# Value projection merged into the query/key projection in the window-attention loop, with an eight-slot ring for the split value rows

A Trainium2 kernel in raw Bass, reviewed for correctness before it was run.

## The reference

~~~python
import numpy as np
import jax
import jax.numpy as jnp
def _softmax(x, axis=-1):
    return jax.nn.softmax(x, axis=axis)
def _gelu(x):
    return jax.nn.gelu(x, approximate=True)
def _silu(x):
    return jax.nn.silu(x)
def _sigmoid(x):
    return jax.nn.sigmoid(x)
def _layernorm(x, axis=-1, eps=1e-05):
    m = jnp.mean(x, axis=axis, keepdims=True)
    v = jnp.var(x, axis=axis, keepdims=True)
    return (x - m) / jnp.sqrt(v + eps)
def _scatter_add(tgt, idx, src, axis=0):
    return tgt.at[idx].add(src)
def _segment_sum(src, seg, n):
    return jax.ops.segment_sum(src, seg, n)
kernel_name = 'mk_conv_seq_d2_conv_nhwc512_r4_3c9ce2'
def setup_inputs(seed: int=0):
    np.random.seed(seed)
    _w = jnp.asarray
    def _rec_inputs():
        import jax
        import jax.numpy as jnp
        _gk = jax.random.key(seed)
        x = -0.000125 + 0.9999 * jax.random.normal(jax.random.fold_in(_gk, 1), (4, 32, 32, 128), jnp.float32)
        return x
    x = _rec_inputs()
    def _L0_conv_setup():
        import jax, jax.numpy as jnp
        import numpy as np
        WS = (8, 8)
        SS = (4, 4)
        DIM = 128
        HEADS = 16
        HD = DIM // HEADS
        D1 = HD // 2 // 2
        D2 = HD // 2 - D1
        EPS = 1e-05
        B, H, W = (4, 32, 32)
        HIDDEN = int(DIM * 4.0)
        def _layer_norm(x, g, b):
            m = jnp.mean(x, -1, keepdims=True)
            v = jnp.mean((x - m) ** 2, -1, keepdims=True)
            return (x - m) * jax.lax.rsqrt(v + EPS) * g + b
        def _rope_tables():
            wh, ww = WS
            inv1 = 10000.0 ** (-(jnp.arange(D1, dtype=jnp.float32) / D1))
            inv2 = 10000.0 ** (-(jnp.arange(D2, dtype=jnp.float32) / D2))
            rows = jnp.arange(wh, dtype=jnp.float32)[:, None] * inv1
            cols = jnp.arange(ww, dtype=jnp.float32)[:, None] * inv2
            sin1 = jnp.broadcast_to(jnp.sin(rows)[:, None, :], (wh, ww, D1))
            cos1 = jnp.broadcast_to(jnp.cos(rows)[:, None, :], (wh, ww, D1))
            sin2 = jnp.broadcast_to(jnp.sin(cols)[None, :, :], (wh, ww, D2))
            cos2 = jnp.broadcast_to(jnp.cos(cols)[None, :, :], (wh, ww, D2))
            return (sin1, cos1, sin2, cos2)
        def _rope2d(t, tabs):
            sin1, cos1, sin2, cos2 = tabs
            x11 = t[..., :D1]
            x21 = t[..., D1:D1 + D2]
            x12 = t[..., D1 + D2:D1 + D2 + D1]
            x22 = t[..., D1 + D2 + D1:]
            return jnp.concatenate([x11 * cos1 - x12 * sin1, x21 * cos2 - x22 * sin2, x12 * cos1 + x11 * sin1, x22 * cos2 + x21 * sin2], axis=-1)
        def _swin_mask():
            wh, ww = WS
            img = np.zeros((H, W), dtype=np.float32)
            cnt = 0
            for hs in (slice(0, -wh), slice(-wh, -SS[0]), slice(-SS[0], None)):
                for ws in (slice(0, -ww), slice(-ww, -SS[1]), slice(-SS[1], None)):
                    img[hs, ws] = cnt
                    cnt += 1
            mw = img.reshape(H // wh, wh, W // ww, ww).transpose(0, 2, 1, 3).reshape(-1, wh * ww)
            diff = mw[:, None, :] - mw[:, :, None]
            return jnp.asarray(np.where(diff != 0, -100.0, 0.0).astype(np.float32))
        key = jax.random.key(seed)
        ks = jax.random.split(key, 14)
        s = 0.02
        return {'x': jax.random.normal(ks[0], (B, H, W, DIM), jnp.float32), 'attn_mask': _swin_mask(), 'norm1_g': jnp.ones((DIM,), jnp.float32), 'norm1_b': jnp.zeros((DIM,), jnp.float32), 'qkv_w': jax.random.normal(ks[1], (3 * DIM, DIM), jnp.float32) * s, 'qkv_b': jnp.zeros((3 * DIM,), jnp.float32), 'proj_w': jax.random.normal(ks[2], (DIM, DIM), jnp.float32) * s, 'proj_b': jnp.zeros((DIM,), jnp.float32), 'norm2_g': jnp.ones((DIM,), jnp.float32), 'norm2_b': jnp.zeros((DIM,), jnp.float32), 'fc1_w': jax.random.normal(ks[3], (2 * HIDDEN, DIM), jnp.float32) * s, 'fc1_b': jnp.zeros((2 * HIDDEN,), jnp.float32), 'fc2_w': jax.random.normal(ks[4], (DIM, HIDDEN), jnp.float32) * s, 'fc2_b': jnp.zeros((DIM,), jnp.float32)}
    _L0_conv_all = _L0_conv_setup()
    _L0_conv_in = {k: v for k, v in _L0_conv_all.items() if k in ('attn_mask', 'norm1_g', 'norm1_b', 'qkv_w', 'qkv_b', 'proj_w', 'proj_b', 'norm2_g', 'norm2_b', 'fc1_w', 'fc1_b', 'fc2_w', 'fc2_b')}
    del _L0_conv_all
    def _L1_conv_setup():
        import jax, jax.numpy as jnp
        import numpy as np
        C = 128
        CQK = C // 8
        key = jax.random.key(seed)
        ks = jax.random.split(key, 8)
        B, H, W = (4, 16, 16)
        inputs = jax.random.normal(ks[0], (B, H, W, C), dtype=jnp.float32)
        Wq = jax.random.normal(ks[1], (C, CQK), dtype=jnp.float32) * (1.0 / np.sqrt(C))
        bq = jnp.zeros((CQK,), dtype=jnp.float32)
        Wk = jax.random.normal(ks[2], (C, CQK), dtype=jnp.float32) * (1.0 / np.sqrt(C))
        bk = jnp.zeros((CQK,), dtype=jnp.float32)
        Wv = jax.random.normal(ks[3], (C, C), dtype=jnp.float32) * (1.0 / np.sqrt(C))
        bv = jnp.zeros((C,), dtype=jnp.float32)
        gamma = jnp.zeros((1,), dtype=jnp.float32) + 0.5
        return {'inputs': inputs, 'Wq': Wq, 'bq': bq, 'Wk': Wk, 'bk': bk, 'Wv': Wv, 'bv': bv, 'gamma': gamma}
    _L1_conv_all = _L1_conv_setup()
    _L1_conv_in = {k: v for k, v in _L1_conv_all.items() if k in ('Wq', 'bq', 'Wk', 'bk', 'Wv', 'bv', 'gamma')}
    del _L1_conv_all
    return {'x': x, 'L0_conv_attn_mask': _L0_conv_in['attn_mask'], 'L0_conv_norm1_g': _L0_conv_in['norm1_g'], 'L0_conv_norm1_b': _L0_conv_in['norm1_b'], 'L0_conv_qkv_w': _L0_conv_in['qkv_w'], 'L0_conv_qkv_b': _L0_conv_in['qkv_b'], 'L0_conv_proj_w': _L0_conv_in['proj_w'], 'L0_conv_proj_b': _L0_conv_in['proj_b'], 'L0_conv_norm2_g': _L0_conv_in['norm2_g'], 'L0_conv_norm2_b': _L0_conv_in['norm2_b'], 'L0_conv_fc1_w': _L0_conv_in['fc1_w'], 'L0_conv_fc1_b': _L0_conv_in['fc1_b'], 'L0_conv_fc2_w': _L0_conv_in['fc2_w'], 'L0_conv_fc2_b': _L0_conv_in['fc2_b'], 'L1_conv_Wq': _L1_conv_in['Wq'], 'L1_conv_bq': _L1_conv_in['bq'], 'L1_conv_Wk': _L1_conv_in['Wk'], 'L1_conv_bk': _L1_conv_in['bk'], 'L1_conv_Wv': _L1_conv_in['Wv'], 'L1_conv_bv': _L1_conv_in['bv'], 'L1_conv_gamma': _L1_conv_in['gamma']}
def reference(x, L0_conv_attn_mask, L0_conv_norm1_g, L0_conv_norm1_b, L0_conv_qkv_w, L0_conv_qkv_b, L0_conv_proj_w, L0_conv_proj_b, L0_conv_norm2_g, L0_conv_norm2_b, L0_conv_fc1_w, L0_conv_fc1_b, L0_conv_fc2_w, L0_conv_fc2_b, L1_conv_Wq, L1_conv_bq, L1_conv_Wk, L1_conv_bk, L1_conv_Wv, L1_conv_bv, L1_conv_gamma):
    import jax
    import jax.numpy as jnp
    def _L0_conv_ref(x, attn_mask, norm1_g, norm1_b, qkv_w, qkv_b, proj_w, proj_b, norm2_g, norm2_b, fc1_w, fc1_b, fc2_w, fc2_b):
        import jax, jax.numpy as jnp
        import numpy as np
        WS = (8, 8)
        SS = (4, 4)
        DIM = 128
        HEADS = 16
        HD = DIM // HEADS
        D1 = HD // 2 // 2
        D2 = HD // 2 - D1
        EPS = 1e-05
        B, H, W = (4, 32, 32)
        HIDDEN = int(DIM * 4.0)
        def _layer_norm(x, g, b):
            m = jnp.mean(x, -1, keepdims=True)
            v = jnp.mean((x - m) ** 2, -1, keepdims=True)
            return (x - m) * jax.lax.rsqrt(v + EPS) * g + b
        def _rope_tables():
            wh, ww = WS
            inv1 = 10000.0 ** (-(jnp.arange(D1, dtype=jnp.float32) / D1))
            inv2 = 10000.0 ** (-(jnp.arange(D2, dtype=jnp.float32) / D2))
            rows = jnp.arange(wh, dtype=jnp.float32)[:, None] * inv1
            cols = jnp.arange(ww, dtype=jnp.float32)[:, None] * inv2
            sin1 = jnp.broadcast_to(jnp.sin(rows)[:, None, :], (wh, ww, D1))
            cos1 = jnp.broadcast_to(jnp.cos(rows)[:, None, :], (wh, ww, D1))
            sin2 = jnp.broadcast_to(jnp.sin(cols)[None, :, :], (wh, ww, D2))
            cos2 = jnp.broadcast_to(jnp.cos(cols)[None, :, :], (wh, ww, D2))
            return (sin1, cos1, sin2, cos2)
        def _rope2d(t, tabs):
            sin1, cos1, sin2, cos2 = tabs
            x11 = t[..., :D1]
            x21 = t[..., D1:D1 + D2]
            x12 = t[..., D1 + D2:D1 + D2 + D1]
            x22 = t[..., D1 + D2 + D1:]
            return jnp.concatenate([x11 * cos1 - x12 * sin1, x21 * cos2 - x22 * sin2, x12 * cos1 + x11 * sin1, x22 * cos2 + x21 * sin2], axis=-1)
        def _swin_mask():
            wh, ww = WS
            img = np.zeros((H, W), dtype=np.float32)
            cnt = 0
            for hs in (slice(0, -wh), slice(-wh, -SS[0]), slice(-SS[0], None)):
                for ws in (slice(0, -ww), slice(-ww, -SS[1]), slice(-SS[1], None)):
                    img[hs, ws] = cnt
                    cnt += 1
            mw = img.reshape(H // wh, wh, W // ww, ww).transpose(0, 2, 1, 3).reshape(-1, wh * ww)
            diff = mw[:, None, :] - mw[:, :, None]
            return jnp.asarray(np.where(diff != 0, -100.0, 0.0).astype(np.float32))
        wh, ww = WS
        N = wh * ww
        nH, nW = (H // wh, W // ww)
        nWin = nH * nW
        B_ = B * nWin
        tabs = _rope_tables()
        shortcut = x
        xn = _layer_norm(x, norm1_g, norm1_b)
        xs = jnp.roll(xn, (-SS[0], -SS[1]), axis=(1, 2))
        xw = xs.reshape(B, nH, wh, nW, ww, DIM).transpose(0, 1, 3, 2, 4, 5).reshape(B_, N, DIM)
        qkv = xw @ qkv_w.T + qkv_b
        qkv = qkv.reshape(B_, N, 3, HEADS, HD).transpose(2, 0, 3, 1, 4)
        q, k, v = (qkv[0], qkv[1], qkv[2])
        q = _rope2d(q.reshape(-1, wh, ww, HD), tabs).reshape(B_, HEADS, N, HD)
        k = _rope2d(k.reshape(-1, wh, ww, HD), tabs).reshape(B_, HEADS, N, HD)
        scale = HD ** (-0.5)
        attn = jnp.einsum('bhnd,bhmd->bhnm', q * scale, k)
        attn = attn.reshape(B, nWin, HEADS, N, N) + attn_mask[None, :, None]
        attn = jax.nn.softmax(attn.reshape(B_, HEADS, N, N), axis=-1)
        out = jnp.einsum('bhnm,bhmd->bhnd', attn, v).transpose(0, 2, 1, 3).reshape(B_, N, DIM)
        out = out @ proj_w.T + proj_b
        out = out.reshape(B, nH, nW, wh, ww, DIM).transpose(0, 1, 3, 2, 4, 5).reshape(B, H, W, DIM)
        out = jnp.roll(out, (SS[0], SS[1]), axis=(1, 2))
        x = shortcut + out
        y = _layer_norm(x, norm2_g, norm2_b)
        h = y @ fc1_w.T + fc1_b
        a, gate = jnp.split(h, 2, axis=-1)
        h = jax.nn.silu(gate) * a
        y = h @ fc2_w.T + fc2_b
        return x + y
    def _L1_conv_ref(inputs, Wq, bq, Wk, bk, Wv, bv, gamma):
        import jax, jax.numpy as jnp
        import numpy as np
        C = 128
        CQK = C // 8
        B, H, W, Cc = inputs.shape
        N = H * W
        f = jnp.einsum('bhwc,cd->bhwd', inputs, Wq) + bq
        g = jnp.einsum('bhwc,cd->bhwd', inputs, Wk) + bk
        h = jnp.einsum('bhwc,cd->bhwd', inputs, Wv) + bv
        f = f.reshape(B, N, -1)
        g = g.reshape(B, N, -1)
        h = h.reshape(B, N, -1)
        s = jnp.einsum('bnd,bmd->bnm', f, g)
        beta = jax.nn.softmax(s, axis=-1)
        o = jnp.einsum('bnm,bmc->bnc', beta, h)
        o = o.reshape(B, H, W, Cc)
        return gamma * o + inputs
    def _gn(v, G=32, eps=1e-05):
        B_, H_, W_, C_ = v.shape
        g = v.reshape(B_, H_, W_, G, C_ // G)
        m = jnp.mean(g, axis=(1, 2, 4), keepdims=True)
        s = jnp.var(g, axis=(1, 2, 4), keepdims=True)
        return ((g - m) / jnp.sqrt(s + eps)).reshape(v.shape)
    def _ln_c(v, eps=1e-06):
        m = jnp.mean(v, axis=-1, keepdims=True)
        s = jnp.var(v, axis=-1, keepdims=True)
        return (v - m) / jnp.sqrt(s + eps)
    def _ln_t(v, eps=1e-05):
        m = jnp.mean(v, axis=-1, keepdims=True)
        s = jnp.var(v, axis=-1, keepdims=True)
        return (v - m) / jnp.sqrt(s + eps)
    def _to_tokens(v):
        B_, H_, W_, C_ = v.shape
        return v.reshape(B_, H_ * W_, C_)
    def _from_tokens(t, like):
        return t.reshape(like.shape)
    x = _L0_conv_ref(x, L0_conv_attn_mask, L0_conv_norm1_g, L0_conv_norm1_b, L0_conv_qkv_w, L0_conv_qkv_b, L0_conv_proj_w, L0_conv_proj_b, L0_conv_norm2_g, L0_conv_norm2_b, L0_conv_fc1_w, L0_conv_fc1_b, L0_conv_fc2_w, L0_conv_fc2_b)
    x = _L1_conv_ref(x, L1_conv_Wq, L1_conv_bq, L1_conv_Wk, L1_conv_bk, L1_conv_Wv, L1_conv_bv, L1_conv_gamma)
    return x
_drawn_inputs = setup_inputs
def setup_inputs(seed=0):
    import zlib
    import numpy as np
    out = dict(_drawn_inputs(seed))
    spreads = {'L0_conv_norm1_g': (1.0, 0.6),
     'L0_conv_norm1_b': (0.0, 0.8),
     'L0_conv_qkv_b': (0.0, 0.1),
     'L0_conv_proj_b': (0.0, 0.1),
     'L0_conv_norm2_g': (1.0, 0.6),
     'L0_conv_norm2_b': (0.0, 0.8),
     'L0_conv_fc1_b': (0.0, 0.758),
     'L0_conv_fc2_b': (0.0, 0.1),
     'L1_conv_bq': (0.0, 0.1),
     'L1_conv_bk': (0.0, 2.0),
     'L1_conv_bv': (0.0, 0.271)}
    factors = {'L0_conv_qkv_w': 4.637, 'L0_conv_fc1_w': 2.988, 'L0_conv_fc2_w': 2.933}
    for name, (base, spread) in spreads.items():
        noise = np.random.default_rng([zlib.crc32(name.encode()), seed]).standard_normal(out[name].shape)
        drawn = base * np.exp(spread * noise) if base else spread * noise
        out[name] = jnp.asarray(drawn.astype(out[name].dtype))
    for name, factor in factors.items():
        out[name] = (out[name] * factor).astype(out[name].dtype)
    return out
~~~

## The kernel before

This version passed the check below.

Parts that the change does not touch are left out, as marked.

~~~python
from contextlib import ExitStack
import concourse.bass as bass
import numpy as np
from concourse import mybir
F32 = mybir.dt.float32
F16 = mybir.dt.float16
BF16 = mybir.dt.bfloat16
ALU = mybir.AluOpType
ACT = mybir.ActivationFunctionType
AX = mybir.AxisListType
B, H, W, DIM = 4, 32, 32, 128
WIN, SHIFT = 8, 4
HEADS, HD = 16, 8
NWIN = (H // WIN) * (W // WIN)
WTOK = WIN * WIN
WPAIRS = NWIN // 2
PAIRS = WPAIRS * B
TOK = B * H * W
CHUNK = 512
CHUNKS = TOK // CHUNK
TPC = CHUNK // 128
HIDDEN = 4 * DIM
HBLK = HIDDEN // 128
SPLIT = HBLK - 1
CQK = DIM // 8
NB = H * W
BT = NB // 128
EPS = 1e-5
WSCALE = 64.0
MSCALE = 256.0
VSCALE = 16.0
ROWS = 32
HP = HEADS // 2
MAXROW = 3 * HD
BUFS = 4
def at(start, size):
    return bass.ds(start, size)
def build(nc, t):
    ctx = ExitStack()
    with ctx:
        def sb(name, shape, dt=F32):
            return ctx.enter_context(nc.sbuf_tensor(name, shape, dt))
        def sem(name):
            return ctx.enter_context(nc.semaphore(name))
# ... lines 45 to 52 left out
        sel33 = sb("sel33", [33, 128], F16)
        rope = sb("rope", [128, 2, 2, HD])
        ident = sb("ident", [128, 128])
        ident16 = sb("ident16", [128, 128], F16)
# ... lines 57 to 76 left out
        mask_any = sb("mask_any", [128, 1])
        x_all = sb("x_all", [128, PAIRS, DIM])
        a_all = sb("a_all", [128, PAIRS, 2, HP, HD])
        ah = sb("ah", [128, 2, TPC, 128], F16)
        al = sb("al", [128, 2, TPC, 128], F16)
# ... lines 82 to 86 left out
        veps2 = sb("veps2", [128, 2, TPC])
        rstd2 = sb("rstd2", [128, 2, TPC])
        nmean2 = sb("nmean2", [128, 2, TPC])
        nmr2 = sb("nmr2", [128, 2, TPC])
        yn = sb("yn", [128, 2, CHUNK])
        y_t = sb("y_t", [128, 2, 2, CHUNK], F16)
        wait_here = sb("wait_here", [128, 1])
        warm2 = sb("warm2", [128, 1])
        until_mlp = ExitStack()
        mask_f = until_mlp.enter_context(nc.sbuf_tensor("mask_f", [128, 2, WPAIRS, WTOK], F32))
        mask16 = until_mlp.enter_context(nc.sbuf_tensor("mask16", [128, 3, 2, WPAIRS, WTOK], BF16))
        xn_all = until_mlp.enter_context(nc.sbuf_tensor("xn_all", [128, PAIRS, 2, 128], F16))
        v_hi = until_mlp.enter_context(nc.sbuf_tensor("v_hi", [128, 2, HP, 2, 2, HD + 1], F16))
        v_lo = until_mlp.enter_context(nc.sbuf_tensor("v_lo", [128, 2, HP, 2, 2, HD + 1], F16))
        q_rows = until_mlp.enter_context(nc.sbuf_tensor("q_rows", [128, BUFS, HEADS, ROWS], F16))
        k_rows = until_mlp.enter_context(nc.sbuf_tensor("k_rows", [128, 2, HEADS, ROWS], F16))
        k_t = until_mlp.enter_context(nc.sbuf_tensor("k_t", [128, BUFS, 4, 4, 128], F16))
        ps = ctx.enter_context(nc.psum_tensor("ps", [128, 8, 512], F32))
        const_loaded = sem("const_loaded")
        ln_loaded = sem("ln_loaded")
        turn_loaded = sem("turn_loaded")
        gains_loaded = sem("gains_loaded")
        qkv_loaded = sem("qkv_loaded")
        mask_loaded = sem("mask_loaded")
        attn_loaded = sem("attn_loaded")
        rest_loaded = sem("rest_loaded")
# ... lines 113 to 136 left out
        fc2_w_scaled = sem("fc2_w_scaled")
        fc2_w_hi = sem("fc2_w_hi")
        fc2_w_lo = sem("fc2_w_lo")
        ident_scaled = sem("ident_scaled")
        ln_stats = sem("ln_stats")
        ln_pool = sem("ln_pool")
        ln_rstd = sem("ln_rstd")
        ln_norm = sem("ln_norm")
        ln_hi = sem("ln_hi")
        ln_turned = sem("ln_turned")
        ln_ready = sem("ln_ready")
        qk_done = sem("qk_done")
        v_done = sem("v_done")
        rope_done = sem("rope_done")
        vhi_done = sem("vhi_done")
        vlo_done = sem("vlo_done")
        r_done = sem("r_done")
        hi_done = sem("hi_done")
        lo_done = sem("lo_done")
        t1_done = sem("t1_done")
        qt_ready = sem("qt_ready")
        kz_ready = [sem(f"kz_ready{u}") for u in range(2)]
        s_done = sem("s_done")
        max_done = sem("max_done")
        mhi_done = sem("mhi_done")
        mlo_done = sem("mlo_done")
        t2_done = sem("t2_done")
        q2_ready = sem("q2_ready")
        st_done = sem("st_done")
        exp_done = sem("exp_done")
        phi_done = sem("phi_done")
        plo_done = sem("plo_done")
        pv_done = sem("pv_done")
        rec_done = sem("rec_done")
        norm_done = sem("norm_done")
        def wait(eng, s, value):
            if not isinstance(value, int) or value > 0:
                eng.wait_ge(s, value)
        block = ctx.enter_context(nc.Block())
        REST = ((fc1_w, "fc1_w"), (fc1_b, "fc1_b"), (fc2_w, "fc2_w"), (proj_b, "proj_b"),
                (cols, "cols"), (fg_w, "fg_w"), (fg_b, "fg_b"), (wv, "wv"), (bv, "bv"))
        REST_LOADS = 16 * len(REST)
# ... lines 179 to 202 left out
        PRJ_BANK, YT_BANK, OUT_BANK = 5, 0, 7
        GATE_BANK, UP_BANK = (1, 2), (3, 6)
        FIRST_BANK, FIRST_CHUNK = 4, 3
# ... lines 206 to 213 left out
        def mlp_pool(pool):
# ... lines 215 to 223 left out
            def low_of_a(c, u):
                pool.wait_ge(a_hi, c + 1)
                wait(pool, a_turned, c - 1)
                pool.tensor_tensor(al[:, u].rearrange("p t d -> p (t d)"),
                                   a_all[:, at(c * TPC, TPC)].rearrange("p t e h d -> p (t e h d)"),
                                   ah[:, u].rearrange("p t d -> p (t d)"), ALU.subtract).then_inc(a_lo, 1)
            def residual(c, u):
                pool.wait_ge(rest_loaded, REST_LOADS)
# ... lines 232 to 234 left out
            def low_of_h(b, k):
                pool.wait_ge(hh_done, b * SPLIT + k + 1)
                wait(pool, h_used, b * HBLK)
                pool.tensor_tensor(hl[:, k, :], hid[:, k, :], hh[:, k, :], ALU.subtract).then_inc(hl_done, 1)
            def body(c, u):
                if in_range(c, 0):
# ... lines 241 to 256 left out
            def early(left):
# ... lines 258 to 261 left out
                if left == 4:
                    pool.wait_ge(fc1_w_hi, 1)
                    pool.tensor_tensor(fc1_w16[:, 1, :], w_scaled[:], fc1_w16[:, 0, :], ALU.subtract).then_inc(fc1_w_lo, 1)
                    low_of_a(1, 1)
                    rstd_of(0, 0)
                if left == 1:
                    residual(1, 1)
                if left == 0:
                    pool.wait_ge(fc2_w_hi, 1)
                    pool.tensor_tensor(fc2_w16[:, 1], fc2_ws[:, 0:SPLIT], fc2_w16[:, 0], ALU.subtract).then_inc(fc2_w_lo, 1)
            def pads():
                for k, (rows, value) in enumerate(((mh[:], 0.0), (mconst[:], 0.0), (mconst[0:2], 1.0),
# ... lines 274 to 276 left out
                    wait(pool, pads_set, k)
                    pool.memset(rows, value).then_inc(pads_set, 1)
                pool.wait_ge(pads_set, PADS)
            return body, early
        def mlp_pe(pe):
# ... lines 282 to 291 left out
            def fc2(b, k):
# ... lines 293 to 298 left out
                else:
# ... lines 300 to 303 left out
                    last.then_inc(h_used, 1)
            def project(c, u):
                pe.wait_ge(at_ready, c + 1)
                wait(pe, x1_ready, c)
# ... lines 308 to 362 left out
            def body(c, u):
                v = 1 - u
                if in_range(c, 0):
                    project(c, u)
                if in_range(c, 1):
                    for k in range(HBLK - 1):
# ... lines 369 to 381 left out
                    fc2(c - 1, SPLIT)
                    fc2(c - 1, 1)
                if in_range(c, 0):
                    turn_y(c, u)
                if in_range(c, 1):
                    fc2(c - 1, 2)
                    for k in range(TPC):
                        last = pe.matmul(ps[:, OUT_BANK, 128 * k:128 * k + 128], x1[:, v, k, :], ident_s[:],
                                         start=False, stop=True, skip_group_check=True)
                    last.then_inc(mlp_done, 1)
            def early(left):
                if left == 5:
                    pe.wait_ge(rope_done, PAIRS)
                    turn_a_waits(0)
                    turn_a(0, 0)
                if left == 4:
                    pe.wait_ge(qt_ready, PAIRS)
                    pe.wait_ge(proj_w_lo, 1)
                    project(0, 0)
                if left == 3:
                    bias()
                if left == 2:
                    pe.wait_ge(fc1_b_ready, 1)
                    turn_a_waits(1)
                    turn_a(1, 1)
                    pe.wait_ge(mlo_done, PAIRS)
                    turn_y(0, 0)
                if left == 1:
                    pe.wait_ge(exp_done, PAIRS)
                    pe.wait_ge(fc1_w_lo, 1)
                    fc1(0, 0, 0)
# ... lines 413 to 543 left out
        def mlp_act(act):
# ... lines 545 to 553 left out
            def high_of_a(c, u):
                act.wait_ge(norm_done, min(c * TPC + TPC, PAIRS) if isinstance(c, int) else PAIRS)
                wait(act, a_turned, c - 1)
                wait(act, a_lo, c - 1)
# ... lines 558 to 626 left out
        with ExitStack() as st:
            def tmp(name, shape, dt=F32):
                return st.enter_context(nc.sbuf_tensor(name, shape, dt))
# ... lines 630 to 636 left out
            xn = tmp("xn", [128, 4, CHUNK])
            mrest = tmp("mrest", [128, 2, WPAIRS, WTOK])
            ta = tmp("ta", [128, 2, 2, HEADS, HD])
            tb = tmp("tb", [128, 2, 2, HEADS, HD])
            rot = tmp("rot", [128, 2, 2, HEADS, HD])
            qk_t = tmp("qk_t", [128, 2, 2, 4, 128], F16)
            q_t2 = tmp("q_t2", [128, 2, 4, 128], F16)
            e_buf = tmp("e_buf", [128, 2, HEADS, WTOK])
            p_hi = tmp("p_hi", [128, 2, HEADS, WTOK], F16)
            p_lo = tmp("p_lo", [128, 2, HEADS, WTOK], F16)
            rec = tmp("rec", [128, 2, HP, 2])
            S_BANK, ST_BANK, QKV_BANK, T1_BANK, T2_BANK, PV_BANK = 0, 2, 4, 5, 6, 7
            qkv_ps = ps[:, QKV_BANK, :]
            mx_ps = ps[:, S_BANK, 0:HEADS]
            v_ps = ps[:, T2_BANK, 256:256 + DIM]
            t1_ps = ps[:, T1_BANK, :].bitcast(F16).rearrange("p (a c q) -> p a c q", a=2, c=4)
            t2_ps = ps[:, T2_BANK, 0:256].bitcast(F16).rearrange("p (c q) -> p c q", c=4)
            pv_ps = ps[:, PV_BANK, 0:HP * 4 * (HD + 1)].rearrange("p (h e r d) -> p h e r d", h=HP, e=2, r=2)
            FIRST, LAST = -2, PAIRS + 2
            LOOP_FROM, LOOP_TO = 12, PAIRS - 4
            LN_BANK = (PV_BANK, ST_BANK) + (T1_BANK,) * (CHUNKS - 2)
            LN_STEP = {2 * c - 3: c for c in range(2, CHUNKS)}
            def ln_chunk(n, first=0):
                return LN_STEP.get(n - first) if isinstance(n, int) else None
            def nothing(left):
                pass
            def first_steps(body):
                for n in range(FIRST, 0):
                    body(n, n // 2, n % WPAIRS)
            def other_steps(eng, body, mlp_early):
                for n in range(0, LOOP_FROM):
                    body(n, n // 2, n % WPAIRS)
                with eng.Fori(0, (LOOP_TO - LOOP_FROM) // WPAIRS) as it:
                    for k in range(LOOP_FROM, LOOP_FROM + WPAIRS):
                        body(it * WPAIRS + k, it * (WPAIRS // 2) + k // 2, k % WPAIRS)
                for n in range(LOOP_TO, LAST + 1):
                    body(n, n // 2, n % WPAIRS)
                    mlp_early(LAST - n)
            def steps(eng, body, mlp_early):
                first_steps(body)
                other_steps(eng, body, mlp_early)
            def at_step(n, step):
                return isinstance(n, int) and n == step
            def valid(n, lag):
                return not isinstance(n, int) or 0 <= n - lag < PAIRS
            ATTN = ((sel33, "sel33"), (rope, "rope"), (identb, "identb"), (proj_w, "proj_w"))
            @block.sync
# ... lines 684 to 704 left out
            def pe_pairs(pe):
# ... lines 706 to 722 left out
                pe.wait_ge(rows_set, 3)
                def project(out, i, cols):
                    for n, (xs, ws) in enumerate(((0, 0), (0, 1), (1, 0))):
                        pe.matmul(out, xn_all[:, at(i, 1), xs, :].rearrange("p a q -> p (a q)"),
                                  qkv_w16[:, ws, cols], start=(n == 0), stop=False, skip_group_check=True)
                    return pe.matmul(out, sel33[:], qkv_b16[:, cols], start=False, stop=True,
                                     skip_group_check=True)
                def masked(bank, w, side, parts):
                    for part in range(parts):
                        for b in range(2):
                            mm = mask16[:, part, side, w:w + 1, :].broadcast_to([128, 8, WTOK])
                            pe.matmul(ps[:, bank + b, :].rearrange("p (h k) -> p h k", h=8), identb[:], mm,
                                      start=(part == 0), stop=False, skip_group_check=True)
                def scores(queries, keys, w, parts):
                    masked(S_BANK, w, 0, parts)
                    for c in range(4):
                        for e in range(2):
                            rows = slice(64 * e, 64 * e + 64)
                            last = pe.matmul(
                                ps[rows, S_BANK + c // 2, 256 * (c % 2):256 * (c % 2) + 256]
# ... lines 743 to 745 left out
                def scores_turned(keys, queries, w, parts):
                    masked(ST_BANK, w, 1, parts)
                    for h in range(HEADS):
                        for e in range(2):
                            rows = slice(64 * e, 64 * e + 64)
                            last = pe.matmul(ps[rows, ST_BANK + h // 8, WTOK * (h % 8):WTOK * (h % 8) + WTOK],
                                             keys[:, h % 4, h // 4, rows], queries[:, h // 4, rows],
                                             start=False, stop=True, skip_group_check=True)
                    return last
                def turn(out, rows):
                    for c in range(4):
                        last = pe.transpose(out[:, c, :], rows[:, 4 * c:4 * c + 4, :].rearrange("p h r -> p (h r)"),
                                            ident16[:])
                    return last
                def body(n, it, w, parts):
                    r = w % BUFS
                    u = r % 2
                    v = 1 - u
                    if valid(n, -2):
                        wait(pe, rope_done, n + 2)
                        pe.wait_ge(ln_ready, (n + 2) // TPC + 1 if isinstance(n, int) and n < LOOP_FROM else CHUNKS)
                        project(qkv_ps[:, 0:2 * DIM], n + 2, slice(0, 2 * DIM)).then_inc(qk_done, 1)
                    if at_step(n, -2):
                        pe.wait_ge(mask_top, 1)
                        pe.matmul(ps[0:1, T1_BANK, 0:1], mask_max[:], ln_const[:, 2, 0:1], start=True,
                                  stop=True).then_inc(mask_summed, 1)
                    if at_step(n, -1):
                        pe.wait_ge(mask_known, 1)
                        rest.append(pe.value_load(mask_any[0:1, 0:1].bitcast(mybir.dt.int32)))
                    if valid(n, -1):
                        wait(pe, lo_done, n + 2)
                        wait(pe, qt_ready, n + 1)
                        if ln_chunk(n, 1):
                            pe.wait_ge(ln_ready, ln_chunk(n, 1) + 1)
                        turn(t1_ps[:, 0], q_rows[:, (r + 1) % BUFS])
                        turn(t1_ps[:, 1], k_rows[:, v]).then_inc(t1_done, 1)
                    if valid(n, 0):
                        pe.wait_ge(kz_ready[u], it * 64 + 64)
                        wait(pe, mlo_done, n)
                        scores(qk_t[:, u, 0], k_t[:, r], w, parts).then_inc(s_done, 1)
                    if ln_chunk(n):
                        pe.wait_ge(qt_ready, n + 2)
                        ln_turn(ln_chunk(n))
                    if valid(n, 1):
                        wait(pe, q2_ready, n)
                        wait(pe, exp_done, n - 1)
                        if at_step(n, 1):
                            pe.wait_ge(ln_ready, 2)
                        scores_turned(k_t[:, (r - 1) % BUFS], q_t2[:, v], (w - 1) % WPAIRS, parts).then_inc(st_done, 1)
                    if valid(n, 3):
                        wait(pe, plo_done, n - 2)
                        wait(pe, norm_done, n - 3)
                        for hp in range(HP):
                            out = pv_ps[:, hp].rearrange("p e r d -> p (e r d)")
                            for k, (p, vals) in enumerate(((p_hi, v_hi), (p_hi, v_lo), (p_lo, v_hi))):
                                last = pe.matmul(out, p[:, v, 2 * hp:2 * hp + 2, :].rearrange("p h q -> p (h q)"),
                                                 vals[:, v, hp].rearrange("p e r d -> p (e r d)"),
                                                 start=(k == 0 and hp == 0), stop=(k == 2), skip_group_check=True)
                        last.then_inc(pv_done, 1)
                    if valid(n, 1):
                        wait(pe, vlo_done, n - 1)
                        wait(pe, q2_ready, n)
                        project(v_ps, n - 1, slice(2 * DIM, 3 * DIM)).then_inc(v_done, 1)
                    if valid(n, 0):
                        wait(pe, mlo_done, n + 1)
                        wait(pe, q2_ready, n)
                        turn(t2_ps, q_rows[:, r]).then_inc(t2_done, 1)
                    if at_step(n, -2):
                        ln_turn(1)
                rest = []
                first_steps(lambda n, it, r: body(n, it, r, 1))
                def other_pairs(parts):
                    pe.wait_ge(mask_lo if parts > 1 else mask_hi, 1)
                    other_steps(pe, lambda n, it, r: body(n, it, r, parts), mlp_pe(pe)[1])
                return rest[0], other_pairs
            @block.vector
            def _(dve):
# ... lines 823 to 842 left out
                def ln_lo_of(c):
                    dve.wait_ge(ln_hi, c + 1)
                    dve.tensor_tensor(xn_all[:, TPC * c:TPC * c + TPC, 1, :],
                                      ps[:, LN_BANK[c], :].rearrange("p (t q) -> p t q", t=TPC),
                                      xn_all[:, TPC * c:TPC * c + TPC, 0, :], ALU.subtract).then_inc(ln_ready, 1)
                ln_stats_of(0)
                dve.wait_ge(gains_loaded, 16)
# ... lines 850 to 858 left out
                dve.scalar_tensor_tensor(out=qkv_b16[32:33, :], in0=b_sum[32:33, :], scalar=WSCALE,
                                         in1=qkv_b16[32:33, :], op0=ALU.mult, op1=ALU.subtract).then_inc(qkv_b_ready, 1)
                ln_lo_of(0)
                dve.wait_ge(mask_loaded, 16)
# ... lines 863 to 866 left out
                def body(n, it, w):
                    r = w % BUFS
                    u = r % 2
                    v = 1 - u
                    if valid(n, -2):
                        dve.wait_ge(qk_done, n + 3)
                        wait(dve, r_done, n + 1)
                        x = qkv_ps[:, 0:2 * DIM].rearrange("p (a h d) -> p a h d", a=2, h=HEADS)
                        for dst, k in ((ta, 0), (tb, 1)):
                            last = dve.tensor_tensor(dst[:, u], x,
                                                     rope[:, k].unsqueeze(2).broadcast_to([128, 2, HEADS, HD]), ALU.mult)
                        last.then_inc(rope_done, 1)
                    if at_step(n, -2):
                        dve.wait_ge(mask_summed, 1)
                        dve.tensor_copy(mask_any[0:1, :], ps[0:1, T1_BANK, 0:1]).then_inc(mask_known, 1)
                    if at_step(n, -1):
                        ln_lo_of(1)
                        ln_stats_of(2)
                    if valid(n, -1):
                        dve.wait_ge(t1_done, n + 2)
                        dve.tensor_copy(qk_t[:, v], t1_ps).then_inc(qt_ready, 1)
                    if at_step(n, -1):
                        ln_stats_of(3)
                    if valid(n, 2):
                        dve.wait_ge(vhi_done, n - 1)
                        for e in range(2):
                            rows = slice(64 * e, 64 * e + 64)
                            last = dve.tensor_tensor(
                                v_lo[rows, u, :, e, :, 0:HD], v_ps[rows, :].rearrange("p (h r d) -> p h r d", r=2, d=HD),
                                v_hi[rows, u, :, e, :, 0:HD], ALU.subtract)
                        last.then_inc(vlo_done, 1)
                    if valid(n, 0):
                        dve.wait_ge(s_done, n + 1)
                        dve.tensor_reduce(mx_ps, ps[:, S_BANK:S_BANK + 2, :].rearrange("p b (h k) -> p (b h) k", h=8),
                                          AX.X, ALU.max).then_inc(max_done, 1)
                        dve.wait_ge(max_done, n + 1)
                        hi = q_rows[:, r, :, MAXROW]
                        lo = q_rows[:, r, :, MAXROW + 1]
                        dve.tensor_scalar(hi, mx_ps, -1.0 / MSCALE, None, ALU.mult).then_inc(mhi_done, 1)
                        dve.wait_ge(mhi_done, n + 1)
                        dve.scalar_tensor_tensor(out=lo, in0=mx_ps, scalar=-1.0 / MSCALE, in1=hi,
                                                 op0=ALU.mult, op1=ALU.subtract).then_inc(mlo_done, 1)
                    if ln_chunk(n):
                        ln_lo_of(ln_chunk(n))
                    if at_step(n, 0) or at_step(n, 1):
                        ln_stats_of(4 + 2 * n)
                        ln_stats_of(5 + 2 * n)
                    if valid(n, 3):
                        i = n - 3
                        dve.wait_ge(pv_done, n - 2)
                        dve.reciprocal(rec[:, v], pv_ps[:, :, :, 0, HD]).then_inc(rec_done, 1)
                        dve.wait_ge(rec_done, n - 2)
                        for r in range(2):
                            rows = slice(64 * r, 64 * r + 64)
                            last = dve.tensor_tensor(
                                a_all[rows, at(i, 1)].rearrange("p a e h d -> p h (a e) d"),
                                pv_ps[rows, :, :, r, 0:HD],
                                rec[rows, v].unsqueeze(3).broadcast_to([64, HP, 2, HD]), ALU.mult)
                        last.then_inc(norm_done, 1)
                steps(dve, body, mlp_dve(dve)[1])
            @block.scalar
            def _(act):
# ... lines 929 to 934 left out
                for dst, name in ATTN:
                    act.dma_start(dst[:], t[name]).then_inc(attn_loaded, 16)
                def copy(out, in_):
                    return act.activation(out, in_, ACT.Copy)
                def ln_hi_of(c):
                    act.wait_ge(ln_turned, c + 1)
                    copy(xn_all[:, TPC * c:TPC * c + TPC, 0, :],
                         ps[:, LN_BANK[c], :].rearrange("p (t q) -> p t q", t=TPC)).then_inc(ln_hi, 1)
                def ln_norm_of(c, tiles=range(TPC)):
# ... lines 944 to 951 left out
                act.wait_ge(rows_set, 3)
                act.activation(warm[:], v_hi[:, 0, 0, 0, 0, 0:1], ACT.Exp)
                act.wait_ge(gains_ready, 1)
                act.wait_ge(qkv_loaded, 32)
                act.activation(w_scaled[:, 0:3 * DIM], qkv_w[:], ACT.Identity, bias=0.0, scale=gains[:, 0:1])\
                    .then_inc(qkv_w_scaled, 1)
                act.wait_ge(qkv_w_scaled, 1)
                copy(qkv_w16[:, 0, :], w_scaled[:, 0:3 * DIM]).then_inc(qkv_w_hi, 1)
                ln_hi_of(0)
                ln_norm_of(1)
                def body(n, it, w):
                    r = w % BUFS
                    u = r % 2
                    v = 1 - u
                    if isinstance(n, int):
                        mlp_act(act)[2](LAST - n)
                    if valid(n, -2):
                        act.wait_ge(r_done, n + 3)
                        copy(q_rows[:, (r + 2) % BUFS, :, 0:16].rearrange("p h (r d) -> p h r d", r=2),
                             rot[:, u, 0].unsqueeze(2).broadcast_to([128, HEADS, 2, HD]))
                        wait(act, t1_done, n + 1)
                        copy(k_rows[:, u].rearrange("p h (r d) -> p h r d", d=HD)[:, :, 0:3:2, :],
                             rot[:, u, 1].unsqueeze(2).broadcast_to([128, HEADS, 2, HD])).then_inc(hi_done, 1)
                    if at_step(n, -2):
                        ln_hi_of(1)
                    if at_step(n, -1):
                        act.wait_ge(qt_ready, 1)
                        act.wait_ge(keys_set, 1)
                        for j in (2, 3):
                            rows = slice(ROWS * j, ROWS * j + ROWS)
                            act.dma_start(k_t[rows, 0, j], qk_t[rows, 0, 1]).then_inc(kz_ready[0], 16)
                        act.wait_ge(mask_loaded, 16)
                        copy(mask16[:, 0], mask_f[:]).then_inc(mask_hi, 1)
                        ln_norm_of(2)
                    if at_step(n, 0):
# ... lines 987 to 989 left out
                        act.wait_ge(proj_w_scaled, 1)
                        copy(proj_w16[:, 0, :], proj_ws[:]).then_inc(proj_w_hi, 1)
                    if ln_chunk(n):
                        ln_hi_of(ln_chunk(n))
                    if valid(n, 1):
                        act.wait_ge(st_done, n)
                        wait(act, plo_done, n - 2)
                        act.activation(e_buf[:, v], ps[:, ST_BANK:ST_BANK + 2, :].rearrange("p b (h q) -> p (b h) q", h=8),
                                       ACT.Exp).then_inc(exp_done, 1)
                    if valid(n, 0):
                        act.wait_ge(t2_done, n + 1)
                        copy(q_t2[:, u], t2_ps).then_inc(q2_ready, 1)
                    if valid(n, 1):
                        act.wait_ge(v_done, n)
                        wait(act, pv_done, n - 2)
                        for e in range(2):
                            rows = slice(64 * e, 64 * e + 64)
                            last = copy(v_hi[rows, v, :, e, :, 0:HD],
                                        v_ps[rows, :].rearrange("p (h r d) -> p h r d", r=2, d=HD))
                        last.then_inc(vhi_done, 1)
                        act.wait_ge(exp_done, n)
                        copy(p_hi[:, v], e_buf[:, v]).then_inc(phi_done, 1)
                    if at_step(n, 0):
                        mlp_act(act)[3]()
                    for ahead in (1, 2):
                        c = ln_chunk(n, -ahead)
                        if c and c > 3:
                            ln_norm_of(c, range(2 * (2 - ahead), 2 * (2 - ahead) + 2))
                steps(act, body, mlp_act(act)[1])
            @block.gpsimd
            def _(pool):
                for k, (part, value) in enumerate(((v_hi[:], 0.0), (v_lo[:], 0.0),
                                                   (v_hi[0:64, :, :, 0, :, HD:HD + 1], WSCALE),
                                                   (v_hi[64:128, :, :, 1, :, HD:HD + 1], WSCALE))):
                    if k >= 1:
                        pool.wait_ge(v_set, k)
                    pool.memset(part, value).then_inc(v_set, 1)
                pool.wait_ge(v_set, 4)
                pool.memset(k_t[:, 0:2].bitcast(F32), 0.0).then_inc(keys_set, 1)
                pool.wait_ge(ln_loaded, 16)
                def ln_rstd_of(c):
                    pool.wait_ge(ln_stats, 2 * c + 2)
                    pool.tensor_tensor(veps[:, c, :], mv[:, c, :, 1], ln_const[:, 1, :], ALU.add).then_inc(ln_pool, 1)
                    pool.tensor_tensor(nmean[:, c, :], mv[:, c, :, 0], ln_const[:, 2, :], ALU.mult).then_inc(ln_pool, 1)
# ... lines 1034 to 1039 left out
                pool.wait_ge(qkv_w_hi, 1)
                pool.tensor_tensor(qkv_w16[:, 1, :], w_scaled[:, 0:3 * DIM], qkv_w16[:, 0, :], ALU.subtract)\
                    .then_inc(qkv_w_lo, 1)
                pool.wait_ge(rows_set, 3)
                def body(n, it, w):
                    r = w % BUFS
                    u = r % 2
                    k = (r + 2) % BUFS
                    if valid(n, -2):
                        pool.wait_ge(rope_done, n + 3)
                        wait(pool, lo_done, n + 2)
                        pool.tensor_tensor(
# ... lines 1052 to 1054 left out
                            .then_inc(r_done, 1)
                    if valid(n, 2):
                        pool.wait_ge(phi_done, n - 1)
                        pool.tensor_tensor(p_lo[:, u], e_buf[:, u], p_hi[:, u], ALU.subtract).then_inc(plo_done, 1)
                    if valid(n, -2):
                        pool.wait_ge(hi_done, n + 3)
                        pool.tensor_tensor(q_rows[:, k, :, 16:24], rot[:, u, 0], q_rows[:, k, :, 0:8], ALU.subtract)
                        pool.memset(q_rows[:, k, :, MAXROW:MAXROW + 2], 0.0)
                        pool.tensor_tensor(k_rows[:, u, :, 8:16], rot[:, u, 1], k_rows[:, u, :, 0:8], ALU.subtract)\
                            .then_inc(lo_done, 1)
                    if at_step(n, -1):
# ... lines 1066 to 1127 left out
        E_BUFS, H_BUFS, LAG, AHEAD = 3, 4, 2, 9
        TILES = B * BT
        PADS = 8
# ... lines 1131 to 1179 left out
        def rows_of(dve, b, h):
# ... lines 1181 to 1184 left out
            dve.scalar_tensor_tensor(out=xr[:, b % 3, 512 * h:512 * h + 512], in0=ps[:, fg_bank(b, h), :],
                                     scalar=fg_b[:, 0:1], in1=fgh[:, count % 2, :], op0=ALU.add,
                                     op1=ALU.subtract).then_inc(fg_ready, 1)
        def low_values(dve, b, h):
            dve.wait_ge(v4_hi, 2 * b + h + 1)
            dve.scalar_tensor_tensor(out=val[:, b % 2, 1, 4 * h:4 * h + 4, 0:DIM],
                                     in0=ps[:, v_bank(b, h), :].rearrange("p (n d) -> p n d", n=4),
                                     scalar=VSCALE, in1=val[:, b % 2, 0, 4 * h:4 * h + 4, 0:DIM],
                                     op0=ALU.mult, op1=ALU.subtract).then_inc(v4_ready, 1)
        def maxima_turned(dve, b, bank):
            dve.wait_ge(mt_done, b + 1)
# ... lines 1196 to 1217 left out
        def pe_mlp(pe):
            body, early, bias = mlp_pe(pe)
            pe.wait_ge(fc2_w_lo, 1)
            pe.wait_ge(ident_scaled, 1)
            pe.wait_ge(vlo_done, PAIRS)
            mlp_steps(pe, body)
        @block.vector
# ... lines 1225 to 1239 left out
        def other_half(eng, b, h, side):
            eng.wait_ge(fg_ready, fg_count(b, h))
            part = slice(512 * h, 512 * h + 512)
            rows, other = slice(64 * side, 64 * side + 64), slice(64 - 64 * side, 128 - 64 * side)
            eng.dma_start(yr[rows, b % 3, part], xr[other, b % 3, part]).then_inc(y_ready[b % 3], 16)
        def maxima_of_step(T):
            if T == 0:
# ... lines 1247 to 1254 left out
        def pe_last(pe):
# ... lines 1256 to 1284 left out
            def values(T):
# ... lines 1286 to 1288 left out
                pe.wait_ge(eh_done, T + 1)
                def term(j, i, n, weights, part, first, last):
                    return pe.matmul(pv4[:, j, i, 0:DIM + 1], weights[:, T % H_BUFS, 128 * n:128 * n + 128],
                                     val[:, b % 2, part, m, 0:DIM + 1], start=first, stop=last,
# ... lines 1293 to 1364 left out
        def _(dve):
# ... lines 1366 to 1414 left out
            for T in range(TILES + LAG):
# ... lines 1416 to 1429 left out
                if b < B:
                    if by_vector(T):
                        dve.wait_ge(eh_done, T + 1)
                        wait(dve, pv4_done, T - H_BUFS + 1)
                        dve.tensor_tensor(el[:, T % H_BUFS, :], e4[:, T % E_BUFS, :], eh[:, T % H_BUFS, :],
                                          ALU.subtract).then_inc(el_last, 1)
                if n == 1 and b >= 1:
                    for j in range(3):
# ... lines 1438 to 1453 left out
        def _(pool):
            for T in range(TILES):
                if not by_vector(T):
                    pool.wait_ge(eh_done, T + 1)
                    wait(pool, pv4_done, T - H_BUFS + 1)
                    pool.tensor_tensor(el[:, T % H_BUFS, :], e4[:, T % E_BUFS, :], eh[:, T % H_BUFS, :],
                                       ALU.subtract).then_inc(el_done, 1)
        @block.sync
        def _(sp):
# ... lines 1463 to 1497 left out
def kernel(**inputs):
# ... lines 1499 to 1518 left out
    data = {
# ... lines 1520 to 1535 left out
        "fg_w": np.concatenate([np.tile(L1("Wq"), (1, 4)), np.tile(L1("Wk"), (1, 4))], 1),
        "fg_b": np.stack([np.concatenate([np.tile(L1("bq"), 4), np.tile(L1("bk"), 4)]), low], 1),
# ... lines 1538 to 1543 left out
    for name, v in data.items():
        v = np.ascontiguousarray(v)
        arrays["in_" + name] = v
        t[name] = nc.dram_tensor("in_" + name, v.shape, mybir.dt.from_np(v.dtype), kind="ExternalInput").ap()
    t["out"] = nc.dram_tensor("out", (B, NB, DIM), F32, kind="ExternalOutput").ap()
# ... lines 1549 to 1553 left out
~~~

## The change

The kernel now projects queries, keys and values of a window pair in one 384-column matmul group into the QKV bank, instead of a separate value projection three steps later in the T2 bank. ScalarE and VectorE split the values into their high and low fp16 halves in the same step as the rotary multiply. The halves wait in `WPAIRS` slots until the pair's PV product. This gives TensorE fewer, wider matmuls, frees a quarter of the T2 bank and takes the value copies out of the exp/`p_hi` part of the ScalarE step.

~~~diff
--- before.py
+++ after.py
@@ -95,10 +95,12 @@
         until_mlp = ExitStack()
         mask_f = until_mlp.enter_context(nc.sbuf_tensor("mask_f", [128, 2, WPAIRS, WTOK], F32))
         mask16 = until_mlp.enter_context(nc.sbuf_tensor("mask16", [128, 3, 2, WPAIRS, WTOK], BF16))
         xn_all = until_mlp.enter_context(nc.sbuf_tensor("xn_all", [128, PAIRS, 2, 128], F16))
-        v_hi = until_mlp.enter_context(nc.sbuf_tensor("v_hi", [128, 2, HP, 2, 2, HD + 1], F16))
-        v_lo = until_mlp.enter_context(nc.sbuf_tensor("v_lo", [128, 2, HP, 2, 2, HD + 1], F16))
+        v_hi_flat = until_mlp.enter_context(nc.sbuf_tensor("v_hi", [128, WPAIRS * HP * 4 * (HD + 1)], F16))
+        v_hi = v_hi_flat[:].rearrange("p (n h e r d) -> p n h e r d", n=WPAIRS, h=HP, e=2, r=2)
+        v_lo_flat = until_mlp.enter_context(nc.sbuf_tensor("v_lo", [128, WPAIRS * HP * 4 * (HD + 1)], F16))
+        v_lo = v_lo_flat[:].rearrange("p (n h e r d) -> p n h e r d", n=WPAIRS, h=HP, e=2, r=2)
         q_rows = until_mlp.enter_context(nc.sbuf_tensor("q_rows", [128, BUFS, HEADS, ROWS], F16))
         k_rows = until_mlp.enter_context(nc.sbuf_tensor("k_rows", [128, 2, HEADS, ROWS], F16))
         k_t = until_mlp.enter_context(nc.sbuf_tensor("k_t", [128, BUFS, 4, 4, 128], F16))
         ps = ctx.enter_context(nc.psum_tensor("ps", [128, 8, 512], F32))
@@ -145,9 +147,8 @@
         ln_hi = sem("ln_hi")
         ln_turned = sem("ln_turned")
         ln_ready = sem("ln_ready")
         qk_done = sem("qk_done")
-        v_done = sem("v_done")
         rope_done = sem("rope_done")
         vhi_done = sem("vhi_done")
         vlo_done = sem("vlo_done")
         r_done = sem("r_done")
@@ -390,9 +391,9 @@
                                          start=False, stop=True, skip_group_check=True)
                     last.then_inc(mlp_done, 1)
             def early(left):
                 if left == 5:
-                    pe.wait_ge(rope_done, PAIRS)
+                    pe.wait_ge(vlo_done, PAIRS)
                     turn_a_waits(0)
                     turn_a(0, 0)
                 if left == 4:
                     pe.wait_ge(qt_ready, PAIRS)
@@ -647,9 +648,9 @@
             rec = tmp("rec", [128, 2, HP, 2])
             S_BANK, ST_BANK, QKV_BANK, T1_BANK, T2_BANK, PV_BANK = 0, 2, 4, 5, 6, 7
             qkv_ps = ps[:, QKV_BANK, :]
             mx_ps = ps[:, S_BANK, 0:HEADS]
-            v_ps = ps[:, T2_BANK, 256:256 + DIM]
+            v_ps = ps[:, QKV_BANK, 2 * DIM:3 * DIM]
             t1_ps = ps[:, T1_BANK, :].bitcast(F16).rearrange("p (a c q) -> p a c q", a=2, c=4)
             t2_ps = ps[:, T2_BANK, 0:256].bitcast(F16).rearrange("p (c q) -> p c q", c=4)
             pv_ps = ps[:, PV_BANK, 0:HP * 4 * (HD + 1)].rearrange("p (h e r d) -> p h e r d", h=HP, e=2, r=2)
             FIRST, LAST = -2, PAIRS + 2
@@ -763,9 +764,10 @@
                     v = 1 - u
                     if valid(n, -2):
                         wait(pe, rope_done, n + 2)
                         pe.wait_ge(ln_ready, (n + 2) // TPC + 1 if isinstance(n, int) and n < LOOP_FROM else CHUNKS)
-                        project(qkv_ps[:, 0:2 * DIM], n + 2, slice(0, 2 * DIM)).then_inc(qk_done, 1)
+                        wait(pe, vlo_done, n + 2)
+                        project(qkv_ps[:, 0:3 * DIM], n + 2, slice(0, 3 * DIM)).then_inc(qk_done, 1)
                     if at_step(n, -2):
                         pe.wait_ge(mask_top, 1)
                         pe.matmul(ps[0:1, T1_BANK, 0:1], mask_max[:], ln_const[:, 2, 0:1], start=True,
                                   stop=True).then_inc(mask_summed, 1)
@@ -798,15 +800,11 @@
                         for hp in range(HP):
                             out = pv_ps[:, hp].rearrange("p e r d -> p (e r d)")
                             for k, (p, vals) in enumerate(((p_hi, v_hi), (p_hi, v_lo), (p_lo, v_hi))):
                                 last = pe.matmul(out, p[:, v, 2 * hp:2 * hp + 2, :].rearrange("p h q -> p (h q)"),
-                                                 vals[:, v, hp].rearrange("p e r d -> p (e r d)"),
+                                                 vals[:, (w - 3) % WPAIRS, hp].rearrange("p e r d -> p (e r d)"),
                                                  start=(k == 0 and hp == 0), stop=(k == 2), skip_group_check=True)
                         last.then_inc(pv_done, 1)
-                    if valid(n, 1):
-                        wait(pe, vlo_done, n - 1)
-                        wait(pe, q2_ready, n)
-                        project(v_ps, n - 1, slice(2 * DIM, 3 * DIM)).then_inc(v_done, 1)
                     if valid(n, 0):
                         wait(pe, mlo_done, n + 1)
                         wait(pe, q2_ready, n)
                         turn(t2_ps, q_rows[:, r]).then_inc(t2_done, 1)
@@ -886,15 +884,16 @@
                         dve.wait_ge(t1_done, n + 2)
                         dve.tensor_copy(qk_t[:, v], t1_ps).then_inc(qt_ready, 1)
                     if at_step(n, -1):
                         ln_stats_of(3)
-                    if valid(n, 2):
-                        dve.wait_ge(vhi_done, n - 1)
+                    if valid(n, -2):
+                        dve.wait_ge(vhi_done, n + 3)
                         for e in range(2):
                             rows = slice(64 * e, 64 * e + 64)
                             last = dve.tensor_tensor(
-                                v_lo[rows, u, :, e, :, 0:HD], v_ps[rows, :].rearrange("p (h r d) -> p h r d", r=2, d=HD),
-                                v_hi[rows, u, :, e, :, 0:HD], ALU.subtract)
+                                v_lo[rows, (w + 2) % WPAIRS, :, e, :, 0:HD],
+                                v_ps[rows, :].rearrange("p (h r d) -> p h r d", r=2, d=HD),
+                                v_hi[rows, (w + 2) % WPAIRS, :, e, :, 0:HD], ALU.subtract)
                         last.then_inc(vlo_done, 1)
                     if valid(n, 0):
                         dve.wait_ge(s_done, n + 1)
                         dve.tensor_reduce(mx_ps, ps[:, S_BANK:S_BANK + 2, :].rearrange("p b (h k) -> p (b h) k", h=8),
@@ -965,8 +964,15 @@
                     v = 1 - u
                     if isinstance(n, int):
                         mlp_act(act)[2](LAST - n)
                     if valid(n, -2):
+                        act.wait_ge(rope_done, n + 3)
+                        wait(act, pv_done, n - 5)
+                        for e in range(2):
+                            rows = slice(64 * e, 64 * e + 64)
+                            last = copy(v_hi[rows, (w + 2) % WPAIRS, :, e, :, 0:HD],
+                                        v_ps[rows, :].rearrange("p (h r d) -> p h r d", r=2, d=HD))
+                        last.then_inc(vhi_done, 1)
                         act.wait_ge(r_done, n + 3)
                         copy(q_rows[:, (r + 2) % BUFS, :, 0:16].rearrange("p h (r d) -> p h r d", r=2),
                              rot[:, u, 0].unsqueeze(2).broadcast_to([128, HEADS, 2, HD]))
                         wait(act, t1_done, n + 1)
@@ -999,15 +1005,8 @@
                     if valid(n, 0):
                         act.wait_ge(t2_done, n + 1)
                         copy(q_t2[:, u], t2_ps).then_inc(q2_ready, 1)
                     if valid(n, 1):
-                        act.wait_ge(v_done, n)
-                        wait(act, pv_done, n - 2)
-                        for e in range(2):
-                            rows = slice(64 * e, 64 * e + 64)
-                            last = copy(v_hi[rows, v, :, e, :, 0:HD],
-                                        v_ps[rows, :].rearrange("p (h r d) -> p h r d", r=2, d=HD))
-                        last.then_inc(vhi_done, 1)
                         act.wait_ge(exp_done, n)
                         copy(p_hi[:, v], e_buf[:, v]).then_inc(phi_done, 1)
                     if at_step(n, 0):
                         mlp_act(act)[3]()
@@ -1017,9 +1016,9 @@
                             ln_norm_of(c, range(2 * (2 - ahead), 2 * (2 - ahead) + 2))
                 steps(act, body, mlp_act(act)[1])
             @block.gpsimd
             def _(pool):
-                for k, (part, value) in enumerate(((v_hi[:], 0.0), (v_lo[:], 0.0),
+                for k, (part, value) in enumerate(((v_hi_flat[:].bitcast(F32), 0.0), (v_lo_flat[:].bitcast(F32), 0.0),
                                                    (v_hi[0:64, :, :, 0, :, HD:HD + 1], WSCALE),
                                                    (v_hi[64:128, :, :, 1, :, HD:HD + 1], WSCALE))):
                     if k >= 1:
                         pool.wait_ge(v_set, k)
~~~

## The check

The check is the build for the chip, then a run in the instruction-level simulator with its race detector on. The run must end, and the outputs must be finite and agree with the reference within bounds. The ways it can end:

A. it passes
B. a data race: two accesses to the same memory (SBUF, PSUM or DRAM) that nothing orders, a PSUM bank conflict among them
C. a semaphore race: a wait that different increments can meet, or an increment or clear that is not ordered with a wait and can change what the wait sees
D. deadlock or hang: instructions wait on each other for ever, whether the build finds the cycle, the simulator stops, or the run times out
E. NaN or inf turns up in an output or on the way
F. wrong values: finite, but they differ from the reference by more than the check allows
G. a read of memory that was never written or still holds another tile's data, or an access out of bounds
H. the build refuses the kernel: no space, an operand or instruction that the hardware rules do not allow, or a check of the builder such as low-precision accumulation
I. the chip stops the program with an error

## The review, before the run

Constants: `PAIRS` = 32, `WPAIRS` = 8, steps n = -2..34, loop over 12..27.

**QKV bank.** TensorE writes pair n+2 and increments `qk_done`. VectorE reads it for rope (`rope_done`). ScalarE reads `v_ps` after `act.wait_ge(rope_done, n + 3)`, and VectorE reads it again after `dve.wait_ge(vhi_done, n + 3)`. The next write waits `wait(pe, vlo_done, n + 2)`. Reads are serial, so no two engines share the bank. `early(5)`, after step 29, now waits `vlo_done` 32. Safe.

**Projection shape.** 384 fp32 columns fit one bank. One `start` opens the group and the other matmuls accumulate. Safe.

**v_hi / v_lo ring.** Slot (w+2)%8 takes pair n+2 and last held pair n-6. `wait(act, pv_done, n - 5)` means pair n-6 is finished. `v_lo` is ordered through `vhi_done`. PV reads slot (w-3)%8 for pair n-3, already covered by the projection's `vlo_done` wait. Pair 31 is covered by the `early(5)` wait. Negative n gives w = 6, 7, hence slots 0, 1. Safe.

**Initialisation.** 2304 fp16 values per partition bitcast evenly to 1152 fp32. Both constant-column memsets cover all eight slots. Pool waits `v_set` 4 before the layernorm work that the first projection depends on, so ScalarE's write at n = -2 is ordered.

**Deadlock.** VectorE step n needs the start of ScalarE step n. That needs ScalarE n-1, whose `t2_done` n needs VectorE's `mlo_done` n from step n-1. There is no cycle. At step 29, `vlo_done` 32 needs only earlier parts of that step.

**T2 bank.** `pe.wait_ge(vlo_done, PAIRS)` in `pe_mlp` no longer says anything about bank 6. TensorE has already waited `q2_ready` 32 at step 32, so ScalarE's last read there is over. Safe.

**SBUF space.** The two rings add about 6.9 KB per partition. The visible attention buffers come to about 141 KB of roughly 208 KB usable; the omitted ones should fit.

**p_hi and p_lo: least trust.** Both have two slots. At step n ScalarE writes `p_hi[:, v]` for pair n-1, while that slot's previous reader is the PV product of pair n-3, issued by TensorE in the same step n. The old code had `wait(act, pv_done, n - 2)` just before this copy. It was written beside the `v_hi` copy but also protected `p_hi`, and through `phi_done` it protected Pool's `p_lo`. The change removes it. The new `pv_done` wait covers only n-5, and only while `valid(n, -2)`.

For n = 1..31 another line still covers it. ScalarE waits `act.wait_ge(t2_done, n + 1)` before the copy, and TensorE issues that turn after the PV matmuls. The Trainium skill's TensorE page says matmuls complete in program order.

At n = 32, `valid(n, 0)` is false, so there is no t2 turn and no such wait. TensorE runs scores_turned for pair 31 (`st_done` 32), then PV for pair 29 reading `p_hi[:, 1]` and `p_lo[:, 1]`, then increments `pv_done` to 30. ScalarE waits `st_done` 32 and `plo_done` 30, runs exp, waits its own `exp_done` 32, and copies pair 31 into `p_hi[:, 1]`. `st_done` 32 precedes the PV matmuls, and `plo_done` 30 only says that their input was produced. None of these waits implies `pv_done` 30.

Pool inherits the hole: its `p_lo[:, 1]` write for pair 31 waits only `phi_done` 32.

The omitted ScalarE hook at the start of step 32 (`LAST - n` = 2) would have to wait on something after TensorE's step-32 PV to close this. The visible early MLP schedule gives it no reason to.

In time, the exp over 1024 elements probably outlasts the 24 short PV matmuls, so values would likely be right. A detector that works from ordering should still report write-after-read on `p_hi`.

**Numerics.** Scales and hi/lo splits are unchanged.

A 0.17, B 0.71, C 0.02, D 0.03, E 0.01, F 0.02, G 0.01, H 0.02, I 0.01

Forecast: B

## The result

The version failed with a data race.

~~~text
RaceCondition: Single-core race (core 0)
WRITE(p_hi) without proper synchronization with prior op READ(p_hi) which is PE instruction #2704, but this WRITE is only synchronized with PE instructions through #2702.
Prior Instruction I-5161 :  PE Matmult out=[dt.float32@ps_set+3584:[[4096, 128], [1, 36]]] in=[dt.float16@v_lo_set+1440:[[2304, 128], [1, 36]], dt.float16@p_hi_set+1024:[[2048, 128], [1, 128]]] start_tensor_calc=False stop_tensor_calc=False tile_size=(128, 128) tile_position=(0, 0) 
Current Instruction I-1470 : ACT Activation wait:S[exp_done]>=32 out=[dt.float16@p_hi_set+1024:[[2048, 128], [1, 1024]]] in=[dt.float32@e_buf_set+1024:[[2048, 128], [1, 1024]], 0, 1, 0] func=ActivationFunctionType.Copy  update:S[phi_done]++1
~~~

## The repair

A later version passed the same check. Against the failing version:

~~~diff
--- before.py
+++ after.py
@@ -1000,18 +1000,19 @@
                     if valid(n, 1):
                         act.wait_ge(st_done, n)
                         wait(act, plo_done, n - 2)
                         act.activation(e_buf[:, v], ps[:, ST_BANK:ST_BANK + 2, :].rearrange("p b (h q) -> p (b h) q", h=8),
                                        ACT.Exp).then_inc(exp_done, 1)
                     if valid(n, 0):
                         act.wait_ge(t2_done, n + 1)
                         copy(q_t2[:, u], t2_ps).then_inc(q2_ready, 1)
                     if valid(n, 1):
+                        wait(act, pv_done, n - 2)
                         act.wait_ge(exp_done, n)
                         copy(p_hi[:, v], e_buf[:, v]).then_inc(phi_done, 1)
                     if at_step(n, 0):
                         mlp_act(act)[3]()
                     for ahead in (1, 2):
                         c = ln_chunk(n, -ahead)
                         if c and c > 3:
                             ln_norm_of(c, range(2 * (2 - ahead), 2 * (2 - ahead) + 2))
                 steps(act, body, mlp_act(act)[1])
~~~

## Why

One of two removed waits is `wait(act, pv_done, n - 2)` in ScalarE's `valid(n, 1)` part. It stood before the copy into `v_hi` and left together with that copy. It also ordered the next copy, `copy(p_hi[:, v], e_buf[:, v])`, after the PV product that had last read the same slot. The other removed wait, `act.wait_ge(v_done, n)`, gave the same order a second time, at n = 32 too: TensorE issued the value projection that increments `v_done` after the PV matmuls of its step.

`p_hi` has two slots. At step n ScalarE writes pair n-1, and the slot's previous content is pair n-3. TensorE reads pair n-3 in its own step n. `pv_done` reaches n-2 when that product ends, so the old wait was exact for `p_hi` as well as for the two-slot `v_hi`. The new wait, `wait(act, pv_done, n - 5)`, fits the eight-slot ring. It sits under `valid(n, -2)`, so it stops after step 29.

The message can be placed by counting:

- The write carries `wait:S[exp_done]>=32`. The code has `act.wait_ge(exp_done, n)`, so n = 32 and the pair is 31. Here w = 0, u = 0, v = 1, which agrees with `p_hi_set+1024`, the start of slot 1.
- The read takes `v_lo_set+1440`. A slot holds 8 × 36 = 288 elements, and 1440 / 288 = 5. At n = 32, `(w - 3) % WPAIRS` is 5, so this is pair 29. Output `ps_set+3584` is bank 7, column 0, so hp = 0. The `v_lo` operand makes it k = 1, the second PV matmul of that step.

In TensorE's step 32 the code order is `scores_turned(...)` with `st_done`, then the PV matmuls, then `last.then_inc(pv_done, 1)`. ScalarE waits for `st_done` 32, `plo_done` 30 and its own `exp_done` 32, then writes. All three can be met while the PV matmuls are still reading slot 1.

For n = 1 to 31 the wait `act.wait_ge(t2_done, n + 1)` stands before the copy, and TensorE issues that turn after PV. At n = 32 `valid(n, 0)` is false, so that cover ends exactly one step before the copies do.

The message says the write is synchronised "only ... through #2702", while the read is #2704. That fits the last `scores_turned` matmul as #2702 and k = 0 as #2703. How the checker numbers waits is not shown, so this part is only consistent.

The repair adds `wait(act, pv_done, n - 2)` before the `exp_done` wait. At n = 32 it demands 30, which is reached when pair 29's product has ended. This is a cure: a real edge from the last reader to the writer.

It closes no cycle. TensorE's step-32 PV waits for `plo_done` 30 and `norm_done` 29, and neither depends on this copy.

Pool's `p_lo[:, u]` write for pair 31 waits for `phi_done` 32, so it becomes ordered through the same edge. By reading, that write had the same hole. The message names only `p_hi`, so whether the checker would also report `p_lo` is not shown.

The repair leaves the 384-column projection, the value ring, the bitcast memsets, the `v_ps` move and the `vlo_done` wait in `early` as they were. The later version passed with them, so none of them is at fault by this check.

The evidence does not settle whether the failing version's values were wrong, or why the checker names k = 1 rather than k = 0. A wait placed only on the last step would also seem enough, but that is not run.

## On a chip

The missing order exists on a chip too: engines synchronise only through semaphores, and the Trainium skill's big-picture page calls unsynchronised access to the same memory a real hazard. If ScalarE's copy overtook TensorE, pair 31's weights would replace pair 29's in part of that PV product and give wrong finite values without an error. Whether the timing ever lets this happen is not shown.

## The review in hindsight

The review named the fault, the step and the letter. The deciding step was to ask what else the removed wait protected: "It was written beside the `v_hi` copy but also protected `p_hi`". It then tested the remaining cover at the edge of the range: "At n = 32, `valid(n, 0)` is false, so there is no t2 turn and no such wait." The offsets and the wait in the message match its slot 1, pair 29 and pair 31. The review did not mention that the removed `v_done` wait had given the same order.

Its doubt about the omitted ScalarE hook at step 32 is answered by the run: nothing there closed the gap.

One remark is weaker than it sounds: "the exp over 1024 elements probably outlasts the 24 short PV matmuls". By the Trainium skill's ScalarE page the exp takes roughly 1.0 to 1.1 µs. The remark names the short matmuls but not the loads of their 128-column stationary operand, up to 24 of them. At the TensorE page's P / 1.2, about 107 ns each, the loads alone could come to some 2.6 µs; overlap or fast weight load would lower that. PV must also wait for `norm_done` 29, which the copy does not. The guess that values would likely be right was therefore weakly supported, though the forecast of B did not rest on it.

## What to carry to other kernels

When a wait is moved or deleted along with the operation beside it, list every later access on that engine, and on engines that follow it by semaphore, that relied on it. Then find for each the line that still orders it after the access it must follow, for a write the buffer's last reader. If the remaining cover sits under another validity condition, check the first and last trips with numbers: here a wait under `valid(n, 0)` ended one step before the writes under `valid(n, 1)`.
